# A change to a kernel

A Trainium2 kernel in Tile for eight cores. Each change is traced through the code before it is run; then its result is given, and at the end why.

## The inputs

From the reference program:

~~~python
kernel_name = 'mk_adj_preln_d1_adj_r2_5b83a6'
_drawn_inputs = setup_float32
def setup_float32(seed: int=0):
    np.random.seed(seed)
    _w = jnp.asarray
    def _rec_inputs():
        import jax
        import jax.numpy as jnp
        _gk = jax.random.key(0)
        x = 0.0001732 + 1 * jax.random.normal(jax.random.fold_in(_gk, 1), (5120, 64), jnp.float32)
        _a = jax.random.bernoulli(jax.random.fold_in(_gk, 2), 0.000390625, (5120, 5120))
        _af = _a.astype(jnp.float32)
        _af = _af * jax.random.uniform(jax.random.fold_in(_gk, 3), (5120, 5120), jnp.float32, 0.05, 0.02)
        adj = _af
        return (x, adj)
    x, adj = _rec_inputs()
    def _L0_gnn_setup():
        import jax, jax.numpy as jnp
        import numpy as np
        N_USERS = 2048
        N_ITEMS = 3072
        EMB = 64
        LN_EPS = 1e-05
        key = jax.random.key(0)
        ks = jax.random.split(key, 10)
        N = N_USERS + N_ITEMS
        ego = jax.random.normal(ks[0], (N, EMB), jnp.float32)
        adj = (jax.random.uniform(ks[1], (N, N), jnp.float32) < 0.01).astype(jnp.float32) * 0.02
        xav = float(np.sqrt(6.0 / (EMB + EMB)))
        W_u = jax.random.uniform(ks[2], (EMB, EMB), jnp.float32, -xav, xav)
        W_i = jax.random.uniform(ks[3], (EMB, EMB), jnp.float32, -xav, xav)
        diag_u = jax.random.uniform(ks[4], (N_USERS,), jnp.float32, 0.99, 1.01)
        diag_i = jax.random.uniform(ks[5], (N_ITEMS,), jnp.float32, 0.99, 1.01)
        par_u = jax.random.uniform(ks[6], (2,), jnp.float32, 0.0, 0.99)
        par_i = jax.random.uniform(ks[7], (2,), jnp.float32, 0.0, 0.99)
        ln_gamma = jnp.ones((EMB,), jnp.float32)
        ln_beta = jnp.zeros((EMB,), jnp.float32)
        return {'ego_embeddings': ego, 'adj': adj, 'W_u': W_u, 'diag_u': diag_u, 'par_u': par_u, 'W_i': W_i, 'diag_i': diag_i, 'par_i': par_i, 'ln_gamma': ln_gamma, 'ln_beta': ln_beta}
    _L0_gnn_all = _L0_gnn_setup()
    _L0_gnn_in = {k: v for k, v in _L0_gnn_all.items() if k in ('W_u', 'diag_u', 'par_u', 'W_i', 'diag_i', 'par_i', 'ln_gamma', 'ln_beta')}
    del _L0_gnn_all
    return {'x': x, 'adj': adj, 'L0_gnn_W_u': _L0_gnn_in['W_u'], 'L0_gnn_diag_u': _L0_gnn_in['diag_u'], 'L0_gnn_par_u': _L0_gnn_in['par_u'], 'L0_gnn_W_i': _L0_gnn_in['W_i'], 'L0_gnn_diag_i': _L0_gnn_in['diag_i'], 'L0_gnn_par_i': _L0_gnn_in['par_i'], 'L0_gnn_ln_gamma': _L0_gnn_in['ln_gamma'], 'L0_gnn_ln_beta': _L0_gnn_in['ln_beta']}
def setup_float32(seed=0):
    import zlib
    import numpy as np
    out = dict(_drawn_inputs(seed))
    spreads = {'L0_gnn_ln_gamma': (1.0, 0.2), 'L0_gnn_ln_beta': (0.0, 0.1)}
    factors = {'L0_gnn_diag_u': 8.0, 'L0_gnn_W_i': 4.257, 'L0_gnn_diag_i': 8.0}
    for name, (base, spread) in spreads.items():
        noise = np.random.default_rng([zlib.crc32(name.encode()), seed]).standard_normal(out[name].shape)
        drawn = base * np.exp(spread * noise) if base else spread * noise
        out[name] = jnp.asarray(drawn.astype(out[name].dtype))
    for name, factor in factors.items():
        out[name] = (out[name] * factor).astype(out[name].dtype)
    return out
def setup_inputs():
    return {k: jnp.asarray(v).astype(jnp.bfloat16) for k, v in setup_float32(0).items()}
~~~

## The kernel

This version passes the check below.

~~~python
from contextlib import ExitStack
import concourse.bass as bass
import concourse.tile as tile
from concourse import mybir
from concourse.masks import make_identity
F32 = mybir.dt.float32
BF = mybir.dt.bfloat16
ALU = mybir.AluOpType
ACTF = mybir.ActivationFunctionType
ET = mybir.EngineType
EPS = 1e-5
GROUP = [list(range(8))]
GCOLS = [(0, 384), (384, 256)]
def input_shard_spec():
    return {"adj": (None, ("core_a", "core_b", "hbm"))}
def kernel(tc, ins, outs):
    nc = tc.nc
    V, S, P, T = nc.vector, nc.scalar, nc.gpsimd, nc.tensor
    x, adj, out = ins["x"], ins["adj"], outs[0]
    def items(t):
        return t[2048:5120, :].rearrange("(p r m) f -> p r m f", p=128, r=8)
    def users(t):
        return t[0:2048, :].rearrange("(p r m) f -> p r m f", p=128, r=8)
    pid_s = nc.scalar.partition_id()
    pid_v = nc.vector.partition_id()
    stack = ExitStack()
    with tc.sbuf_pool(name="sb", bufs=1) as sp, tc.psum_pool(name="ps", bufs=1) as pp, \
            tc.manual_schedule(engines={ET.PE, ET.Activation, ET.DVE, ET.Pool, ET.SP}):
        E = sp.tile([128, 8, 320], BF, name="E")
        sendN = sp.tile([128, 8, 128], BF, name="sendN")
        RN = sp.tile([128, 8, 128], BF, name="RN")
        sendA = sp.tile([128, 8, 128], BF, name="sendA")
        sendB = sp.tile([128, 8, 128], BF, name="sendB")
        RA = sp.tile([128, 8, 128], BF, name="RA")
        RB = sp.tile([128, 8, 128], BF, name="RB")
        FI = sp.tile([128, 8, 192], BF, name="FI")
        FU = sp.tile([128, 8, 128], BF, name="FU")
        cc = stack.enter_context(tc.collective(
            replica_groups=GROUP, shared_outs=[E[:], RN[:], RA[:], RB[:], FI[:], FU[:]], sems=6))
        X = sp.tile([128, 5, 64], BF, name="X")
        AI = [[sp.tile([128, 6, cw], BF, name=f"AI{g}{u}") for u in range(4)] for g, (c0, cw) in enumerate(GCOLS)]
        AU = [[sp.tile([128, 4, cw], BF, name=f"AU{g}{u}") for u in range(4)] for g, (c0, cw) in enumerate(GCOLS)]
        def load_items(g, u):
            c0, cw = GCOLS[g]
            v = items(adj)[:, 2 * u:2 * u + 2, :, c0:c0 + cw].rearrange("p r m c -> p (r m) c")
            nc.sync.dma_start(out=AI[g][u][:], in_=v)
        def load_users(g, u):
            c0, cw = GCOLS[g]
            v = users(adj)[:, 2 * u:2 * u + 2, :, c0:c0 + cw].rearrange("p r m c -> p (r m) c")
            nc.sync.dma_start(out=AU[g][u][:], in_=v)
        load_users(0, 0)
        load_users(0, 1)
        S.dma_start(out=X[:, 0:3, :], in_=items(x).rearrange("p r m f -> p r (m f)")[:, bass.ds(pid_s, 1), :])
        S.dma_start(out=X[:, 3:5, :], in_=users(x).rearrange("p r m f -> p r (m f)")[:, bass.ds(pid_s, 1), :])
        W = sp.tile([64, 2, 64], BF, name="W")
        Ws = sp.tile([64, 2, 64], BF, name="Ws")
        par = sp.tile([64, 2, 2], BF, name="par")
        aa = sp.tile([64, 2], F32, name="aa")
        DI = sp.tile([128, 8, 3], BF, name="DI")
        DU = sp.tile([128, 8, 2], BF, name="DU")
        gam = sp.tile([128, 64], BF, name="gam")
        bet = sp.tile([128, 64], BF, name="bet")
        epsb = sp.tile([128, 1], F32, name="epsb")
        warm = sp.tile([128, 1], F32, name="warm")
        nc.sync.dma_start(out=DI[:], in_=ins["L0_gnn_diag_i"][:].rearrange("(p r m) -> p r m", p=128, r=8))
        nc.sync.dma_start(out=DU[:], in_=ins["L0_gnn_diag_u"][:].rearrange("(p r m) -> p r m", p=128, r=8))
        S.dma_start(out=W[:, 0, :], in_=ins["L0_gnn_W_i"][:, :])
        S.dma_start(out=W[:, 1, :], in_=ins["L0_gnn_W_u"][:, :])
        load_items(0, 0)
        load_items(0, 1)
        load_users(0, 2)
        load_users(0, 3)
        zz = sp.tile([128, 512], BF, name="zz")
        V.memset(zz[:], 0.0)
        V.memset(epsb[:], EPS)
        V.memset(warm[:], 1.0)
        S.activation(warm[:], warm[:], ACTF.Abs_reciprocal_sqrt)
        ident = sp.tile([128, 128], BF, name="ident")
        make_identity(nc, ident[:])
        P.dma_start(out=par[:, 0, :], in_=ins["L0_gnn_par_i"][:].partition_broadcast(64))
        P.dma_start(out=par[:, 1, :], in_=ins["L0_gnn_par_u"][:].partition_broadcast(64))
        P.tensor_tensor(aa[:], par[:, :, 0], par[:, :, 1], op=ALU.mult)
        P.tensor_tensor(Ws[:], W[:], aa[:].unsqueeze(2).broadcast_to([64, 2, 64]), op=ALU.mult)
        sel = sp.tile([128, 4, 4, 32], BF, name="sel")
        cen = sp.tile([128, 128], BF, name="cen")
        V.tensor_copy(cen[:], ident[:])
        for a in range(2):
            blk = cen[64 * a:64 * a + 64, 64 * a:64 * a + 64]
            V.tensor_scalar(blk, blk, -1.0 / 64, None, op0=ALU.add)
        cen2 = sp.tile([128, 64], BF, name="cen2")
        V.tensor_tensor(cen2[:], ident[:, 0:64], ident[:, 64:128], op=ALU.add)
        V.tensor_scalar(cen2[:], cen2[:], -1.0 / 64, None, op0=ALU.add)
        def bank(tag, dt=F32, bufs=1):
            return pp.tile([128, 512 if dt == F32 else 1024], dt, name=tag, tag=tag, bufs=bufs)
        DT = [sp.tile([128, cw // 64, 40, 64], BF, name=f"DT{g}") for g, (c0, cw) in enumerate(GCOLS)]
        TS = sp.tile([128, 5, 64], BF, name="TS")
        TQ = [[sp.tile([128, 2, 64], BF, name=f"TQ{k}{b}") for b in range(2)] for k in range(5)]
        def tr(A, g, u, lo, hi):
            V.transpose(DT[g][:].bitcast(F32).rearrange("p b (r m) i -> p r m b i", m=5)[:, 2 * u:2 * u + 2, lo:hi],
                        A.bitcast(F32).rearrange("p (r m) (b j) -> p r m b j", r=2, j=32))
        def tr_items(g, u):
            tr(AI[g][u][:], g, u, 0, 3)
        def tr_users(g, u):
            tr(AU[g][u][:], g, u, 3, 5)
        def tp(g):
            return XB[3][:, 256:256 + GCOLS[g][1] // 2]
        fresh = [True]
        def s1(g, u, kind, last=False):
            t = tp(g)
            for r in range(2):
                for mi in range(3 if kind == "i" else 2):
                    m = mi if kind == "i" else 3 + mi
                    src = AI[g][u][:, 3 * r + mi, :] if kind == "i" else AU[g][u][:, 2 * r + mi, :]
                    for k in range(GCOLS[g][1] // 128):
                        T.matmul(t[:, 64 * k:64 * k + 64], lhsT=src[:, 128 * k:128 * k + 128],
                                 rhs=E[:, 2 * u + r, 64 * m:64 * m + 64], start=fresh[0], stop=last, skip_group_check=True)
                        fresh[0] = False
        def replicate_t(g, between=None, after=None):
            c0, cw = GCOLS[g]
            nblk, blk0 = cw // 128, c0 // 128
            S.copy(TS[:, blk0:blk0 + nblk, :].rearrange("p k f -> p (k f)"), tp(g))
            if between:
                between()
            for k in range(nblk):
                q4 = XB[k][:, 256:512]
                for cb in range(4):
                    T.matmul(q4[:, 64 * cb:64 * cb + 64], lhsT=sel[:, cb, :, :].rearrange("p q j -> p (q j)"),
                             rhs=TS[:, blk0 + k, :], start=(g == 0), stop=True, skip_group_check=True)
                for b2 in range(2):
                    S.copy(TQ[blk0 + k][b2][:].rearrange("p c f -> p (c f)"), q4[:, 128 * b2:128 * b2 + 128])
            if after:
                after()
        def s2(g, slot4, steps=None):
            c0, cw = GCOLS[g]
            nblk, blk0 = cw // 128, c0 // 128
            for k, b2, s in steps or [(k, b2, s) for k in range(nblk) for b2 in ([0] if slot4 else [0, 1]) for s in range(2)]:
                for h in range(2):
                    for q in range(4):
                        bb = h if slot4 else b2
                        mv = DT[g][32 * q:32 * q + 32, 2 * k + bb].rearrange("p (d m) (i s) -> p s m d i", m=5, s=2)[:, s]
                        mv = mv[:, 4] if slot4 else mv[:, h:h + 3:2]
                        T.matmul((XB if slot4 else HB)[q][64 * h:64 * h + 64, 0:256 if slot4 else 512],
                                 lhsT=TQ[blk0 + k][bb][32 * q:32 * q + 32, s, :], rhs=mv, start=(g == 0 and k + s + b2 == 0),
                                 stop=(g == 1 and k == 1 and s == 1 and (slot4 or b2 == 1)), skip_group_check=True)
        def keep_warm(n, tag="X3", cols=512):
            wb = bank(tag)
            for _ in range(n):
                T.matmul(wb[:, 0:cols], lhsT=ident[:], rhs=zz[:, 0:cols], start=True, stop=True)
        def exchange(rcv, snd, k):
            inc = cc.remote_dma_broadcast_einops(rcv[:], snd[:], remote_sem=cc.sems[k], rearrange="R p S f -> S p R f")
            cc.wait_inc(cc.sems[k], inc, acquire=[rcv[:]])
        st = sp.tile([128, 5, 6], F32, name="st")
        mv5 = sp.tile([128, 5, 2], F32, name="mv5")
        rs = sp.tile([128, 5], F32, name="rs")
        Dv = sp.tile([128, 5], F32, name="Dv")
        xr = sp.tile([128, 5, 64], BF, name="xr")
        dh = sp.tile([128, 5, 64], BF, name="dh")
        dhT = sp.tile([64, 5, 128], BF, name="dhT")
        e = sp.tile([128, 320], BF, name="e")
        tr_users(0, 0)
        for Dx, lo, hi in [(DI, 0, 3), (DU, 3, 5)]:
            V.tensor_copy(Dv[:, lo:hi], Dx[:, bass.ds(pid_v, 1), :].rearrange("p a m -> p (a m)"))
        for m in range(5):
            V.bn_stats(st[:, m, :], X[:, m, :])
        for m in range(5):
            V.bn_aggr(mv5[:, m, :], st[:, m, :])
        for m in range(5):
            V.tensor_scalar(xr[:, m, :], X[:, m, :], mv5[:, m, 0:1], 0.0, op0=ALU.subtract, op1=ALU.max)
        V.tensor_tensor(dh[:], xr[:], Dv[:].unsqueeze(2).broadcast_to([128, 5, 64]), op=ALU.mult)
        S.activation(rs[:], mv5[:, :, 1], ACTF.Abs_reciprocal_sqrt, bias=epsb[:, 0:1])
        keep_warm(16)
        tpe = bank("X1", BF)
        for m in range(5):
            T.transpose(tpe[0:64, 128 * m:128 * m + 128], dh[:, m, :], ident[:])
        V.tensor_copy(dhT[:, 0:3, :].rearrange("p a f -> p (a f)"), tpe[0:64, 0:384])
        S.copy(dhT[:, 3:5, :].rearrange("p a f -> p (a f)"), tpe[0:64, 384:640])
        ep = bank("X0")
        T.matmul(ep[:, 0:320], lhsT=ident[:], rhs=xr[:].rearrange("p a f -> p (a f)"), start=True, stop=False,
                 skip_group_check=True)
        for m in range(5):
            T.matmul(ep[:, 64 * m:64 * m + 64], lhsT=dhT[:, m, :], rhs=Ws[:, 0 if m < 3 else 1, :], start=False, stop=True,
                     skip_group_check=True)
        V.tensor_tensor(e[:].rearrange("p (m f) -> p m f", m=5), ep[:, 0:320].rearrange("p (m f) -> p m f", m=5),
                        rs[:].unsqueeze(2).broadcast_to([128, 5, 64]), op=ALU.mult)
        inc = cc.remote_dma_broadcast_einops(E[:], e[:], remote_sem=cc.sems[0], repeat="R p f -> S p R f")
        cc.wait_inc(cc.sems[0], inc, acquire=[E[:]])
        V.tensor_copy(AI[0][2][0:1, 0, 0:1], e[0:1, 0:1])
        load_items(0, 2)
        load_items(0, 3)
        for u in range(4):
            load_items(1, u)
            load_users(1, u)
        nc.sync.dma_start(out=gam[:], in_=ins["L0_gnn_ln_gamma"][:].partition_broadcast(128))
        nc.sync.dma_start(out=bet[:], in_=ins["L0_gnn_ln_beta"][:].partition_broadcast(128))
        for b2 in range(2):
            for s in range(2):
                src = ident[:, 64 * b2:64 * b2 + 64].rearrange("p (j s) -> p s j", s=2)[:, s, :]
                P.tensor_copy(sel[:, 2 * b2 + s, :, :], src.unsqueeze(1).broadcast_to([128, 4, 32]))
        base = sp.tile([128, 5, 64], F32, name="base")
        P.tensor_tensor(base[:], xr[:], rs[:].unsqueeze(2).broadcast_to([128, 5, 64]), op=ALU.mult)
        P.tensor_tensor(base[:], base[:], X[:], op=ALU.add)
        P.tensor_tensor(base[:], base[:], bet[:].unsqueeze(1).broadcast_to([128, 5, 64]), op=ALU.add)
        tr_users(0, 1)
        tr_items(0, 0)
        tr_items(0, 1)
        keep_warm(13)
        HB = [bank(f"H{q}") for q in range(4)]
        XB = [bank(f"X{q}") for q in range(4)]
        s1(0, 0, "u")
        s1(0, 1, "u")
        s1(0, 0, "i")
        s1(0, 1, "i")
        for u in range(2, 4):
            tr_users(0, u)
            s1(0, u, "u")
        for u in range(2, 4):
            tr_items(0, u)
            s1(0, u, "i", last=(u == 3))
        replicate_t(0)
        s2(0, False, [(k, b2, s) for k in range(3) for b2 in range(2) for s in range(2)][:-2])
        s2(0, True)
        for u in range(4):
            tr_items(1, u)
            s1(1, u, "i")
            tr_users(1, u)
            s1(1, u, "u", last=(u == 3))
        replicate_t(1, *[lambda s=s: s2(0, False, [(2, 1, s)]) for s in range(2)])
        def ship(B, col, snd, rcv, k):
            for q in range(4):
                src = B[q][:, col:col + 256].rearrange("p (d i) -> p d i", d=8)
                dst = snd[:, :, 32 * q:32 * q + 32]
                if q % 2 == 0:
                    V.tensor_copy(dst, src)
                else:
                    S.copy(dst, src)
            exchange(rcv, snd, k)
        s2(1, False)
        ship(HB, 0, sendA, RA, 1)
        ship(HB, 256, sendB, RB, 2)
        s2(1, True)
        ship(XB, 0, sendN, RN, 3)
        keep_warm(2, "X3")
        F = [bank(t)[:, 0:64] for t in ("H0", "H1", "H2", "H3", "X0")]
        def total(rcv, m):
            for r in range(8):
                for a in range(2):
                    T.matmul(F[m + a], lhsT=rcv[64 * a:64 * a + 64, r, :], rhs=cen[64 * a:64 * a + 64, 64 * a:64 * a + 64],
                             start=(r == 0), stop=(r == 7), skip_group_check=True)
        total(RA, 0)
        total(RB, 2)
        for r in range(8):
            T.matmul(F[4], lhsT=RN[:, r, :], rhs=cen2[:], start=(r == 0), stop=(r == 7))
        va = sp.tile([128, 5], F32, name="va")
        ra = sp.tile([128, 5], F32, name="ra")
        junk = sp.tile([128, 64], F32, name="junk")
        yn = sp.tile([128, 5, 64], F32, name="yn")
        Y = sp.tile([128, 5, 64], BF, name="Y")
        def normalize(m):
            V.scalar_tensor_tensor(Y[:, m, :], yn[:, m, :], ra[:, m:m + 1], base[:, m, :], op0=ALU.mult, op1=ALU.add)
        def var(m):
            S.activation(junk[:], F[m], ACTF.Square, scale=0.125, accum_out=va[:, m:m + 1])
        def rstd(lo, hi):
            S.activation(ra[:, lo:hi], va[:, lo:hi], ACTF.Abs_reciprocal_sqrt, bias=epsb[:, 0:1])
        def gain(m):
            V.tensor_tensor(yn[:, m, :], F[m], gam[:], op=ALU.mult)
        def send(m):
            dst, c, k = (FI, m, 4) if m < 3 else (FU, m - 3, 5)
            return cc.remote_dma_broadcast_einops(dst[:, :, 64 * c:64 * c + 64], Y[:, m, :], remote_sem=cc.sems[k],
                                                  repeat="R p f -> S p R f")
        st1 = sp.tile([128, 6], F32, name="st1")
        mv1 = sp.tile([128, 2], F32, name="mv1")
        V.bn_stats(st1[:], F[1])
        var(0)
        rstd(0, 1)
        gain(1)
        V.bn_aggr(mv1[:], st1[:])
        gain(0)
        S.activation(ra[:, 1:2], mv1[:, 1:2], ACTF.Abs_reciprocal_sqrt, bias=epsb[:, 0:1])
        var(2)
        rstd(2, 3)
        inc = []
        def norm_send(m):
            normalize(m)
            inc.append(send(m))
        norm_send(0)
        norm_send(1)
        gain(2)
        norm_send(2)
        var(3)
        var(4)
        rstd(3, 5)
        gain(3)
        gain(4)
        norm_send(3)
        norm_send(4)
        cc.wait_inc(cc.sems[4], sum(inc[:3]), acquire=[FI[:]])
        cc.wait_inc(cc.sems[5], sum(inc[3:]), acquire=[FU[:]])
        stack.close()
        nc.sync.dma_start(out=items(out), in_=FI[:].rearrange("p r (m f) -> p r m f", f=64))
        nc.scalar.dma_start(out=users(out), in_=FU[:].rearrange("p r (m f) -> p r m f", f=64))
~~~

## The check

Each version is built for the chip and then run in the instruction-level simulator with its race detector on. The run must end, and the outputs must be finite and agree with the reference within bounds. A version can fail by a data race, a semaphore race, a deadlock, NaN or inf, wrong values, a read of memory that it has not written, or a refusal by the build. The simulator fills memory that was never written with NaN and refuses most reads of bytes that still belong to an earlier tile. Tile gives a tile its slot at its first write; tiles of one tag take their slots in the order in which the code first writes them, while other ready work may be reordered; a deadlock over slots is found when the kernel is built.

## Change 1, to the kernel above

~~~diff
--- before.py
+++ after.py
@@ -27,16 +27,12 @@
     with tc.sbuf_pool(name="sb", bufs=1) as sp, tc.psum_pool(name="ps", bufs=1) as pp, \
             tc.manual_schedule(engines={ET.PE, ET.Activation, ET.DVE, ET.Pool, ET.SP}):
         E = sp.tile([128, 8, 320], BF, name="E")
-        sendN = sp.tile([128, 8, 128], BF, name="sendN")
-        RN = sp.tile([128, 8, 128], BF, name="RN")
-        sendA = sp.tile([128, 8, 128], BF, name="sendA")
-        sendB = sp.tile([128, 8, 128], BF, name="sendB")
-        RA = sp.tile([128, 8, 128], BF, name="RA")
-        RB = sp.tile([128, 8, 128], BF, name="RB")
+        snd = [[sp.tile([128, 8, 128], BF, name=f"snd{g}{c}") for c in range(3)] for g in range(2)]
+        rcv = [[sp.tile([128, 8, 128], BF, name=f"rcv{g}{c}") for c in range(3)] for g in range(2)]
         FI = sp.tile([128, 8, 192], BF, name="FI")
         FU = sp.tile([128, 8, 128], BF, name="FU")
         cc = stack.enter_context(tc.collective(
-            replica_groups=GROUP, shared_outs=[E[:], RN[:], RA[:], RB[:], FI[:], FU[:]], sems=6))
+            replica_groups=GROUP, shared_outs=[E[:], *[t[:] for g in rcv for t in g], FI[:], FU[:]], sems=7))
         X = sp.tile([128, 5, 64], BF, name="X")
         AI = [[sp.tile([128, 6, cw], BF, name=f"AI{g}{u}") for u in range(4)] for g, (c0, cw) in enumerate(GCOLS)]
         AU = [[sp.tile([128, 4, cw], BF, name=f"AU{g}{u}") for u in range(4)] for g, (c0, cw) in enumerate(GCOLS)]
@@ -88,12 +84,14 @@
             blk = cen[64 * a:64 * a + 64, 64 * a:64 * a + 64]
             V.tensor_scalar(blk, blk, -1.0 / 64, None, op0=ALU.add)
         cen2 = sp.tile([128, 64], BF, name="cen2")
-        V.tensor_tensor(cen2[:], ident[:, 0:64], ident[:, 64:128], op=ALU.add)
-        V.tensor_scalar(cen2[:], cen2[:], -1.0 / 64, None, op0=ALU.add)
+        id2 = sp.tile([128, 64], BF, name="id2")
+        V.tensor_tensor(id2[:], ident[:, 0:64], ident[:, 64:128], op=ALU.add)
+        V.tensor_scalar(cen2[:], id2[:], -1.0 / 64, None, op0=ALU.add)
         def bank(tag, dt=F32, bufs=1):
             return pp.tile([128, 512 if dt == F32 else 1024], dt, name=tag, tag=tag, bufs=bufs)
         DT = [sp.tile([128, cw // 64, 40, 64], BF, name=f"DT{g}") for g, (c0, cw) in enumerate(GCOLS)]
-        TS = sp.tile([128, 5, 64], BF, name="TS")
+        TS = sp.tile([128, 3, 64], BF, name="TS")
+        TT = [sp.tile([128, 128], BF, name=f"TT{k}") for k in range(2)]
         TQ = [[sp.tile([128, 2, 64], BF, name=f"TQ{k}{b}") for b in range(2)] for k in range(5)]
         def tr(A, g, u, lo, hi):
             V.transpose(DT[g][:].bitcast(F32).rearrange("p b (r m) i -> p r m b i", m=5)[:, 2 * u:2 * u + 2, lo:hi],
@@ -102,53 +100,60 @@
             tr(AI[g][u][:], g, u, 0, 3)
         def tr_users(g, u):
             tr(AU[g][u][:], g, u, 3, 5)
-        def tp(g):
-            return XB[3][:, 256:256 + GCOLS[g][1] // 2]
-        fresh = [True]
-        def s1(g, u, kind, last=False):
-            t = tp(g)
+        def s1_first(u, kind, last=False):
             for r in range(2):
                 for mi in range(3 if kind == "i" else 2):
                     m = mi if kind == "i" else 3 + mi
-                    src = AI[g][u][:, 3 * r + mi, :] if kind == "i" else AU[g][u][:, 2 * r + mi, :]
-                    for k in range(GCOLS[g][1] // 128):
-                        T.matmul(t[:, 64 * k:64 * k + 64], lhsT=src[:, 128 * k:128 * k + 128],
-                                 rhs=E[:, 2 * u + r, 64 * m:64 * m + 64], start=fresh[0], stop=last, skip_group_check=True)
-                        fresh[0] = False
-        def replicate_t(g, between=None, after=None):
-            c0, cw = GCOLS[g]
-            nblk, blk0 = cw // 128, c0 // 128
-            S.copy(TS[:, blk0:blk0 + nblk, :].rearrange("p k f -> p (k f)"), tp(g))
-            if between:
-                between()
-            for k in range(nblk):
-                q4 = XB[k][:, 256:512]
+                    src = AI[0][u][:, 3 * r + mi, :] if kind == "i" else AU[0][u][:, 2 * r + mi, :]
+                    for k in range(3):
+                        T.matmul(HB[3][:, 64 * k:64 * k + 64], lhsT=src[:, 128 * k:128 * k + 128],
+                                 rhs=E[:, 2 * u + r, 64 * m:64 * m + 64], start=(u + r + mi + k == 0 and kind == "u"),
+                                 stop=last, skip_group_check=True)
+        def s1_second(u, kind, last=False):
+            for mi in range(3 if kind == "i" else 2):
+                m = mi if kind == "i" else 3 + mi
+                for r in range(2):
+                    src = AI[1][u][:, 3 * r + mi, :] if kind == "i" else AU[1][u][:, 2 * r + mi, :]
+                    T.matmul(XB[3][64 * r:64 * r + 64, 256:512], lhsT=E[:, 2 * u + r, 64 * m:64 * m + 64], rhs=src,
+                             start=False, stop=last, skip_group_check=True)
+        def replicate_t(g):
+            blk0 = 3 * g
+            if g == 0:
+                S.copy(TS[:].rearrange("p k f -> p (k f)"), HB[3][:, 0:192])
+            else:
+                for k in range(2):
+                    S.copy(TT[k][:], XB[3][:, 256 + 128 * k:384 + 128 * k])
+            for k in range(2 if g else 3):
+                q4 = XB[k][:, 256:512] if g else HB[k][:, 256:512]
                 for cb in range(4):
-                    T.matmul(q4[:, 64 * cb:64 * cb + 64], lhsT=sel[:, cb, :, :].rearrange("p q j -> p (q j)"),
-                             rhs=TS[:, blk0 + k, :], start=(g == 0), stop=True, skip_group_check=True)
+                    b2, s = cb // 2, cb % 2
+                    if g == 0:
+                        lhsT, rhs = sel[:, cb, :, :].rearrange("p q j -> p (q j)"), TS[:, k, :]
+                    else:
+                        lhsT = TT[k][:].rearrange("p (b j s) -> p b s j", b=2, s=2)[:, b2, s].unsqueeze(1).broadcast_to([128, 4, 32])
+                        rhs = id2[:]
+                    T.matmul(q4[:, 64 * cb:64 * cb + 64], lhsT=lhsT, rhs=rhs, start=(g == 0), stop=True, skip_group_check=True)
                 for b2 in range(2):
                     S.copy(TQ[blk0 + k][b2][:].rearrange("p c f -> p (c f)"), q4[:, 128 * b2:128 * b2 + 128])
-            if after:
-                after()
-        def s2(g, slot4, steps=None):
-            c0, cw = GCOLS[g]
-            nblk, blk0 = cw // 128, c0 // 128
-            for k, b2, s in steps or [(k, b2, s) for k in range(nblk) for b2 in ([0] if slot4 else [0, 1]) for s in range(2)]:
-                for h in range(2):
-                    for q in range(4):
-                        bb = h if slot4 else b2
-                        mv = DT[g][32 * q:32 * q + 32, 2 * k + bb].rearrange("p (d m) (i s) -> p s m d i", m=5, s=2)[:, s]
-                        mv = mv[:, 4] if slot4 else mv[:, h:h + 3:2]
-                        T.matmul((XB if slot4 else HB)[q][64 * h:64 * h + 64, 0:256 if slot4 else 512],
-                                 lhsT=TQ[blk0 + k][bb][32 * q:32 * q + 32, s, :], rhs=mv, start=(g == 0 and k + s + b2 == 0),
-                                 stop=(g == 1 and k == 1 and s == 1 and (slot4 or b2 == 1)), skip_group_check=True)
+        def s2(g, B, col, slots):
+            nblk, blk0 = (2, 3) if g else (3, 0)
+            slot4 = slots == (4,)
+            for k in range(nblk):
+                for b2 in [0] if slot4 else [0, 1]:
+                    for s in range(2):
+                        for h in range(2):
+                            for q in range(4):
+                                bb = h if slot4 else b2
+                                mv = DT[g][32 * q:32 * q + 32, 2 * k + bb].rearrange("p (d m) (i s) -> p s m d i", m=5, s=2)[:, s]
+                                m0 = slots[0] if slot4 else slots[0] + h
+                                mv = mv[:, m0:m0 + 3:2] if len(slots) == 4 else mv[:, m0]
+                                T.matmul(B[q][64 * h:64 * h + 64, col:col + (512 if len(slots) == 4 else 256)],
+                                         lhsT=TQ[blk0 + k][bb][32 * q:32 * q + 32, s, :], rhs=mv, start=(k + s + b2 == 0),
+                                         stop=(k == nblk - 1 and s == 1 and (slot4 or b2 == 1)), skip_group_check=True)
         def keep_warm(n, tag="X3", cols=512):
             wb = bank(tag)
             for _ in range(n):
                 T.matmul(wb[:, 0:cols], lhsT=ident[:], rhs=zz[:, 0:cols], start=True, stop=True)
-        def exchange(rcv, snd, k):
-            inc = cc.remote_dma_broadcast_einops(rcv[:], snd[:], remote_sem=cc.sems[k], rearrange="R p S f -> S p R f")
-            cc.wait_inc(cc.sems[k], inc, acquire=[rcv[:]])
         st = sp.tile([128, 5, 6], F32, name="st")
         mv5 = sp.tile([128, 5, 2], F32, name="mv5")
         rs = sp.tile([128, 5], F32, name="rs")
@@ -199,57 +204,71 @@
         base = sp.tile([128, 5, 64], F32, name="base")
         P.tensor_tensor(base[:], xr[:], rs[:].unsqueeze(2).broadcast_to([128, 5, 64]), op=ALU.mult)
         P.tensor_tensor(base[:], base[:], X[:], op=ALU.add)
-        P.tensor_tensor(base[:], base[:], bet[:].unsqueeze(1).broadcast_to([128, 5, 64]), op=ALU.add)
         tr_users(0, 1)
         tr_items(0, 0)
         tr_items(0, 1)
         keep_warm(13)
         HB = [bank(f"H{q}") for q in range(4)]
         XB = [bank(f"X{q}") for q in range(4)]
-        s1(0, 0, "u")
-        s1(0, 1, "u")
-        s1(0, 0, "i")
-        s1(0, 1, "i")
+        def evacuate(g, c, B, col, engines):
+            for q in range(4):
+                engines[q % len(engines)](snd[g][c][:, :, 32 * q:32 * q + 32],
+                                          B[q][:, col:col + 256].rearrange("p (d i) -> p d i", d=8))
+        def exchange(g, c, k):
+            return cc.remote_dma_broadcast_einops(rcv[g][c][:], snd[g][c][:], remote_sem=cc.sems[k],
+                                                  rearrange="R p S f -> S p R f")
+        def ship(c, B, col, k):
+            evacuate(1, c, B, col, [V.tensor_copy, S.copy])
+            cc.wait_inc(cc.sems[k], exchange(1, c, k), acquire=[rcv[1][c][:]])
+        s1_first(0, "u")
+        s1_first(1, "u")
+        s1_first(0, "i")
+        s1_first(1, "i")
         for u in range(2, 4):
             tr_users(0, u)
-            s1(0, u, "u")
+            s1_first(u, "u")
         for u in range(2, 4):
             tr_items(0, u)
-            s1(0, u, "i", last=(u == 3))
+            s1_first(u, "i", last=(u == 3))
         replicate_t(0)
-        s2(0, False, [(k, b2, s) for k in range(3) for b2 in range(2) for s in range(2)][:-2])
-        s2(0, True)
+        s2(0, XB, 0, (4,))
+        evacuate(0, 2, XB, 0, [S.copy])
+        s2(0, HB, 0, (0, 1, 2, 3))
+        evacuate(0, 0, HB, 0, [S.copy])
+        inc = exchange(0, 0, 1)
+        inc += exchange(0, 2, 1)
+        evacuate(0, 1, HB, 256, [S.copy])
+        inc += exchange(0, 1, 1)
+        cc.wait_inc(cc.sems[1], inc, acquire=[t[:] for t in rcv[0]])
+        P.tensor_tensor(base[:], base[:], bet[:].unsqueeze(1).broadcast_to([128, 5, 64]), op=ALU.add)
         for u in range(4):
             tr_items(1, u)
-            s1(1, u, "i")
+            s1_second(u, "i")
             tr_users(1, u)
-            s1(1, u, "u", last=(u == 3))
-        replicate_t(1, *[lambda s=s: s2(0, False, [(2, 1, s)]) for s in range(2)])
-        def ship(B, col, snd, rcv, k):
-            for q in range(4):
-                src = B[q][:, col:col + 256].rearrange("p (d i) -> p d i", d=8)
-                dst = snd[:, :, 32 * q:32 * q + 32]
-                if q % 2 == 0:
-                    V.tensor_copy(dst, src)
+            s1_second(u, "u", last=(u == 3))
+        replicate_t(1)
+        s2(1, HB, 0, (0, 1))
+        ship(0, HB, 0, 2)
+        s2(1, XB, 0, (2, 3))
+        ship(1, XB, 0, 3)
+        s2(1, HB, 256, (4,))
+        ship(2, HB, 256, 4)
+        F = [bank(t)[:, 0:64] for t in ("X0", "X1", "X2", "X3", "H0")]
+        def total(g, c):
+            for r in range(8):
+                if c == 2:
+                    T.matmul(F[4], lhsT=rcv[g][c][:, r, :], rhs=cen2[:], start=(g + r == 0), stop=(g * r == 7))
                 else:
-                    S.copy(dst, src)
-            exchange(rcv, snd, k)
-        s2(1, False)
-        ship(HB, 0, sendA, RA, 1)
-        ship(HB, 256, sendB, RB, 2)
-        s2(1, True)
-        ship(XB, 0, sendN, RN, 3)
-        keep_warm(2, "X3")
-        F = [bank(t)[:, 0:64] for t in ("H0", "H1", "H2", "H3", "X0")]
-        def total(rcv, m):
-            for r in range(8):
-                for a in range(2):
-                    T.matmul(F[m + a], lhsT=rcv[64 * a:64 * a + 64, r, :], rhs=cen[64 * a:64 * a + 64, 64 * a:64 * a + 64],
-                             start=(r == 0), stop=(r == 7), skip_group_check=True)
-        total(RA, 0)
-        total(RB, 2)
-        for r in range(8):
-            T.matmul(F[4], lhsT=RN[:, r, :], rhs=cen2[:], start=(r == 0), stop=(r == 7))
+                    for a in range(2):
+                        T.matmul(F[2 * c + a], lhsT=rcv[g][c][64 * a:64 * a + 64, r, :],
+                                 rhs=cen[64 * a:64 * a + 64, 64 * a:64 * a + 64], start=(g + r == 0), stop=(g * r == 7),
+                                 skip_group_check=True)
+        total(0, 0)
+        total(0, 1)
+        total(1, 0)
+        total(0, 2)
+        total(1, 1)
+        total(1, 2)
         va = sp.tile([128, 5], F32, name="va")
         ra = sp.tile([128, 5], F32, name="ra")
         junk = sp.tile([128, 64], F32, name="junk")
@@ -264,7 +283,7 @@
         def gain(m):
             V.tensor_tensor(yn[:, m, :], F[m], gam[:], op=ALU.mult)
         def send(m):
-            dst, c, k = (FI, m, 4) if m < 3 else (FU, m - 3, 5)
+            dst, c, k = (FI, m, 5) if m < 3 else (FU, m - 3, 6)
             return cc.remote_dma_broadcast_einops(dst[:, :, 64 * c:64 * c + 64], Y[:, m, :], remote_sem=cc.sems[k],
                                                   repeat="R p f -> S p R f")
         st1 = sp.tile([128, 6], F32, name="st1")
@@ -293,8 +312,8 @@
         gain(4)
         norm_send(3)
         norm_send(4)
-        cc.wait_inc(cc.sems[4], sum(inc[:3]), acquire=[FI[:]])
-        cc.wait_inc(cc.sems[5], sum(inc[3:]), acquire=[FU[:]])
+        cc.wait_inc(cc.sems[5], sum(inc[:3]), acquire=[FI[:]])
+        cc.wait_inc(cc.sems[6], sum(inc[3:]), acquire=[FU[:]])
         stack.close()
         nc.sync.dma_start(out=items(out), in_=FI[:].rearrange("p r (m f) -> p r m f", f=64))
         nc.scalar.dma_start(out=users(out), in_=FU[:].rearrange("p r (m f) -> p r m f", f=64))
~~~

### Trace

1. The hunks in order.
 - Six send/receive tiles become `snd[g][c]` and `rcv[g][c]` (12 tiles of 2048 bytes per partition); `sems` goes from 6 to 7.
 - `id2` is split out of `cen2`; `TS` shrinks to 3 blocks; `TT` (two [128,128] tiles) appears.
 - `s1` splits: `s1_first` accumulates in `HB[3][:, 0:192]`, `s1_second` in `XB[3][:, 256:512]`, transposed.
 - `replicate_t` uses HB for g=0, and XB with `TT`/`id2` for g=1.
 - `s2` takes a bank list, column and slots; group 0 is now evacuated and sent separately.
 - The `bet` add moves after the wait on `sems[1]`.
 - `F` moves to tags X0..X3, H0; `total` sums over g; `keep_warm(2)` goes; final semaphores become 5 and 6.

2. Space. The A tiles take 640·40·2 = 51200 bytes, and DT 10·40·64·2 = 51200. The twelve exchange tiles take 24576, E 5120, FI and FU 5120. The remaining tiles are a few KiB each at most. The sum is far below about 208 KiB. PSUM still has eight one-bank tags.

3. `s1_first` start flag. `start=(u + r + mi + k == 0 and kind == "u")` is true only for the first matmul of `s1_first(0, "u")`, which is also first in the code. It writes columns 0:64 and clears the bits of bank H3 over all 128 partitions. k=1 and k=2 then find clear bits in 64:192 and overwrite, and later trips add. The last call, u=3 "i", carries `stop`. E is acquired earlier, and the A tiles are loaded before use. The sum is sound.

4. `replicate_t(0)`. TS is copied from `HB[3][:, 0:192]`, 3·64 columns, which matches `TS[128,3,64]`. Then k=0..2 uses `HB[k][:, 256:512]`, banks H0..H2, never H3. Each cb has start=True; that clears bits but not data, so the four 64-column pieces survive. `TQ[0..2]` is filled from them. The layout is the former one.

5. `s2(0, XB, 0, (4,))`. For k=0, s=0, b2=0 every q and both h have start=True. Output partitions 64h..64h+63 are two whole quadrants, so h=1 does not clear h=0. Bank q gets row tile q only, so two row tiles never share a bank. Trips: k=0..2, s=0..1; stop at k=2, s=1. `mv[:, 4]` is [32,8,32] = 256 columns. Afterwards the bits of 256:512 in X0..X3 are clear.

6. `s2(0, HB, 0, (0,1,2,3))`. `m0 = h`, so `mv[:, h:h+3:2]` gives slots h and h+2, 512 columns. It overwrites TQ's source and the H3 sum. Are those reads finished? The TQ and TS copies read tiles that Tile tracks, and the matmuls also need TQ. That closes the hazard. Columns 0:256 hold slots 0,1 and 256:512 slots 2,3, as `evacuate(0, 0, HB, 0)` and `evacuate(0, 1, HB, 256)` expect.

7. Does `s1_second` with `start=False` everywhere add onto stale data? It writes `XB[3][64r:64r+64, 256:512]`. The last clear of bank X3 is step 5's q=3 start, over both halves. Nothing on PE writes X3 256:512 in between; step 6 is in HB. The Trainium skill's PSUM page states that matmuls land in issue order and that a clear bit means overwrite. So u=0, mi=0, r=0 overwrites partitions 0:64, r=1 overwrites 64:128, and later trips add. For shapes, lhsT [128,64] and rhs [128,256] give [64,256]. The ACT evacuation of X3 0:256 shares the bank, but Tile serializes two engines on one bank of a tensor.

8. `replicate_t(1)`. `TT[k]` holds rows (r, f) and 128 columns c. With `id2[p, f] = 1` where p mod 64 = f, the product adds both r halves. The weight view "(b j s)" at [b2, s] selects column 64·b2 + 2j + s, the column `sel` selects for cb = 2·b2 + s. Broadcasting over 4 gives 128 output rows q·32 + j, so TQ[3], TQ[4] have the right values. `id2` is written by V, under that name, before its first read. The destination is `XB[0]`, `XB[1]` columns 256:512 with start False; step 5 left those bits clear and no write followed, so each piece overwrites.

9. Is the weight operand legal? It is a three-dimensional SBUF access, [128, 4 (step 0), 32 (step 2)], whereas `sel` was flattened. Partitions come from dim 0, and the later dims are element steps, which the operand encoding allows. Whether the builder takes a multi-dimensional lhsT is not shown; no printed line refuses it. This remains a risk, not a finding.

10. Second-group `s2`. `nblk=2, blk0=3`; DT[1] has 4 blocks, and the greatest index 2·1+1 = 3 fits. (0,1) into HB col 0 starts at k+s+b2=0, clearing banks whose group-0 data ACT has read. (2,3) into XB col 0 comes after the TT and TQ reads. (4,) into HB col 256 clears bits of the finished 0:256 columns, whose data `ship(0, ...)` has read before. Each start opens a complete new group, so nothing leaks from group 0.

11. Semaphores. Three exchanges add on `sems[1]`, and one wait takes the full `inc`, acquiring all three `rcv[0]` tiles; no partial count is awaited. `inc` is reset to `[]` before `norm_send`. Second-group waits use 2, 3, 4, and the final ones 5 and 6: seven in all, indices 0..6. Each receive tile is written by one exchange only, so no reuse race arises. Every core issues its sends before its wait, so no cycle follows, whichever engine holds the wait. The issuing engine is not printed.

12. Moved `bet` add. After this add `base` is first read by `normalize`, much later; `bet` was loaded after the E wait. The tile dependency closes this one.

13. `total`. start is `g + r == 0`, first at total(0, c); g=1 never restarts; stop is at g=1, r=7. For every c, total(0,c) comes before total(1,c). F[0..3] each receive one a, hence one row tile per bank; F[4] uses all 128 rows. Slots 0,1 → F[0],F[1]; 2,3 → F[2],F[3]; 4 → F[4], matching Y's order.

14. Tag reuse. F on X0..X3 waits for `ship(1, XB...)`'s copies, and H0 for `ship(2, HB, 256...)`'s. Those depend on `s2` matmuls already earlier on PE, so there is no slot cycle. The removed `keep_warm(2)` only rewrote X3 and carried no needed data.

15. Precision: each partial is rounded to bf16 once per group before the sum, and T of group 1 in two halves. These are small relative errors beside the bf16 rounding already present.

16. Weighing: no fault found. The riskiest access is `s1_second`'s unstarted accumulation in X3, closed by `start=(k + s + b2 == 0)` in `s2(0, XB, 0, (4,))`. The residual doubt is the builder's treatment of the broadcast weights. The forecast is a pass.

Verdict before the run: it passes the check (chance of passing: 80 in 100).

### Result

The version was refused by the build.

~~~text
AssertionError: matmul: the stationary operand (lhsT) lowers to [[128, 128], [0, 4], [2, 32]], which must be a [K, M] pattern with exactly one free dimension (got 3 dims including the partition dim); slice or rearrange lhsT so its free dims merge (the compiler back end: "RHS AP can only have one free dimension")
~~~

## Trying a fix

Step 9 of the trace names the lines but leaves them as a risk: `unsqueeze(1).broadcast_to([128, 4, 32])` over a stride-2 view of `TT[k]` is the message's [[128, 128], [0, 4], [2, 32]]. The 0 and 2 steps cannot merge. The repair must store the fourfold replica contiguously before the matmul.

~~~diff
--- before.py
+++ after.py
@@ -93,4 +93,5 @@
         TS = sp.tile([128, 3, 64], BF, name="TS")
         TT = [sp.tile([128, 128], BF, name=f"TT{k}") for k in range(2)]
+        TR = [sp.tile([128, 4, 4, 32], BF, name=f"TR{k}") for k in range(2)]
         TQ = [[sp.tile([128, 2, 64], BF, name=f"TQ{k}{b}") for b in range(2)] for k in range(5)]
         def tr(A, g, u, lo, hi):
@@ -124,12 +125,14 @@
                 for k in range(2):
                     S.copy(TT[k][:], XB[3][:, 256 + 128 * k:384 + 128 * k])
+                    for cb in range(4):
+                        half = TT[k][:, 64 * (cb // 2):64 * (cb // 2) + 64].rearrange("p (j s) -> p s j", s=2)[:, cb % 2, :]
+                        V.tensor_copy(TR[k][:, cb, :, :], half.unsqueeze(1).broadcast_to([128, 4, 32]))
             for k in range(2 if g else 3):
                 q4 = XB[k][:, 256:512] if g else HB[k][:, 256:512]
                 for cb in range(4):
-                    b2, s = cb // 2, cb % 2
                     if g == 0:
                         lhsT, rhs = sel[:, cb, :, :].rearrange("p q j -> p (q j)"), TS[:, k, :]
                     else:
-                        lhsT = TT[k][:].rearrange("p (b j s) -> p b s j", b=2, s=2)[:, b2, s].unsqueeze(1).broadcast_to([128, 4, 32])
+                        lhsT = TR[k][:, cb, :, :].rearrange("p q j -> p (q j)")
                         rhs = id2[:]
                     T.matmul(q4[:, 64 * cb:64 * cb + 64], lhsT=lhsT, rhs=rhs, start=(g == 0), stop=True, skip_group_check=True)
~~~

Each weight becomes 128 adjacent elements of `TR[k]`, so its free dims merge into one, as those of `sel` do. The copies select column 64·b2 + 2j + s as before. `TR` adds 2048 bytes per partition, and the Vector copies stand after all transposes they could hold up. The copy form is the one that fills `sel`. The main risk is a later fault that the build had not reached, because it stopped here; the other accumulations recount as sound. Chance of passing: 84 in 100.

The patched version passed the check.

The run confirms that a flattened `TR[k]` is accepted and that the whole version passes; it was not run on a chip. The patch cures the fault for the check and keeps the change. It gives up reading `TT[k]` directly, adding eight Vector copies and 2048 bytes per partition. "The repair must store the fourfold replica contiguously" is too strong: four matmuls, one per 32 output partitions, would also give one free dimension each.

## Why change 1 failed

A stationary operand has to reduce to one free dimension. The rule comes from the build's message. Before the change every replicated weight came from `sel`, which stores its four copies in full, so `rearrange("p q j -> p (q j)")` yields 128 contiguous columns.

On a chip. The build refuses this version, so no program exists and nothing reaches a chip.

The trace in hindsight. Step 9 went wrong. It let the operand through because "the operand encoding allows" later element steps and "no printed line refuses it". The general SBUF access rule was assumed to cover the stationary operand of a matmul. What was in print to test it: the other branch flattens `sel`, and every other `lhsT` in the kernel is one run or one stride per partition. Only moving operands, such as `mv`, carry several free dimensions. That contrast deserved more than a residual doubt.

Step 16 then named `s1_second` as the riskiest access, although its accumulation was closed and step 9 was still open. The patched version leaves that accumulation as it was and passes.

Step 11 reached a true conclusion, but its words "whichever engine holds the wait" do not fit: as called here, `cc.wait_inc` executes nothing and holds no engine, and this core's later accesses to the acquired buffers wait for the count.

To carry over. When a change builds a matmul's `lhsT` by `broadcast_to` or a strided rearrange, write out its [step, count] pairs and check that the free dimensions merge into one; a repeat at step 0 ahead of another free dimension does not, whether that dimension is contiguous or strided.
